# A change to a kernel

A Trainium2 kernel in raw Bass. Each change is traced through the code before it is run; then its result is given, and at the end why.

## The inputs

The reference program's inputs, by name, type and shape:

~~~text
x: float32 [64, 32, 256]
itok_B_0_7: int32 [64]
fside_8xS_0: float32 [8, 32]
itok_B_0_15: int32 [64]
L0_cond_weights: float32 [8, 32, 32]
L0_ffn_U: float32 [8, 256, 64]
L0_ffn_V: float32 [8, 64, 256]
L0_ffn_W1: float32 [256, 256]
L0_ffn_b1: float32 [256]
L0_ffn_W2: float32 [256, 8]
L0_ffn_b2: float32 [8]
L1_cond_W: float32 [16, 256, 256]
L1_cond_b: float32 [16, 256]
L1_ffn_gate_w: float32 [64, 256]
L1_ffn_w_gate: float32 [64, 176, 256]
L1_ffn_w_up: float32 [64, 176, 256]
L1_ffn_w_down: float32 [64, 256, 176]
L1_ffn_sh_gate: float32 [352, 256]
L1_ffn_sh_up: float32 [352, 256]
L1_ffn_sh_down: float32 [256, 352]
~~~

## The kernel

This version passes the check below. Parts that the changes do not touch are left out, as marked.

~~~python
from contextlib import ExitStack
import concourse.bass as bass
from concourse import mybir
F32 = mybir.dt.float32
BF16 = mybir.dt.bfloat16
I32 = mybir.dt.int32
U32 = mybir.dt.uint32
ALU = mybir.AluOpType
ACT = mybir.ActivationFunctionType
AX = mybir.AxisListType
P = 128
B, S, D = 64, 32, 256
N = B * S
NS0, NS1 = 8, 16
K0, R0 = 8, 64
E, TOPK, F, FS = 64, 6, 176, 352
CAP = 2 * ((N * TOPK + E - 1) // E)
DC = D // P
G = 4
GT = N // G
TG = GT // P
TT = N // P
BG = B // G
BT = P // S
KR = K0 * R0
KC = KR // P
TJ = CAP // P
H = P // 2
SPACED = CAP + H
SLOTS = E * SPACED
RW = 272
TOK, WGT, EID = D, D + 1, D + 1 + TOPK
QP = 32
K3 = 3 * QP
SR = 8
UN = 8
FR, FT = P, F - P
CU = 64
# ... lines 39 to 50 stand in the diff
    with ctx:
        def sb(name, shape, dt=F32):
# ... lines 53 to 59 stand in the diff
        tri = sb("tri", [P, P], BF16)
# ... lines 61 to 70 stand in the diff
        blank = sb("blank", [H, RW])
        i_q0 = sb("i_q0", [P, TT], I32)
        f_q0 = sb("f_q0", [P, TT])
        i_b0 = sb("i_b0", [K3, B], I32)
        i_b1 = sb("i_b1", [K3, B], I32)
        f_b0 = sb("f_b0", [K3, B])
        f_b1 = sb("f_b1", [K3, B])
        pm = sb("pm", [K3, 1])
        pa = sb("pa", [K3, 1])
        pb = sb("pb", [K3, 1])
        maskq = sb("maskq", [P, NS0, TT], U32)
        bd = sb("bd", [P, TT, P])
        fs_s = sb("fs_s", [NS0, S])
        fs3 = sb("fs3", [K3, S], BF16)
        fsr = sb("fsr", [NS0, S])
        bias0 = sb("bias0", [K3, B, S], BF16)
        cTs = sb("cTs", [P, G, DC, GT])
        W1s = sb("W1s", [P, DC, D])
# ... lines 89 to 91 left out
        VTs = sb("VTs", [P, DC, KR])
        UTs = sb("UTs", [P, KC, D])
        cbs = sb("cbs", [NS1, D])
        cbr = sb("cbr", [NS1, D])
        cb3 = sb("cb3", [K3, D], BF16)
        ohb = sb("ohb", [K3, B, S], BF16)
        cw = sb("cw", [P, BG, DC, D])
        gTs = sb("gTs", [P, DC, E])
        sgus = sb("sgus", [P, DC, 2, FS])
        sds = sb("sds", [P, len(SCH), D])
        base = sb("base", [P, TT, D])
        x_g = sb("x_g", [P, TG, D])
        xT_g = sb("xT_g", [P, DC, GT])
        h0T = sb("h0T", [P, DC, GT])
        hT = sb("hT", [P, DC, GT])
# ... lines 107 to 112 left out
        spread = sb("spread", [P, 2, GT])
        z = sb("z", [P, KC, GT])
        x1T = sb("x1T", [P, DC, GT])
        ctok = sb("ctok", [P, 2, TG, RW])
        Ls = sb("Ls", [P, TG, E])
        Lm = sb("Lm", [P, TG, E])
# ... lines 119 to 127 left out
        sa = sb("sa", [P, TG * E])
        sc = sb("sc", [P, TG * E])
        slf = sb("slf", [P, TOPK, TG])
        sli = sb("sli", [P, 2, TOPK, TG], I32)
        sil = sb("sil", [P, len(SCH), GT])
        hs = sb("hs", [P, len(SCH), GT])
        wall = hs[:, 0, 0:NS0 * S].rearrange("p (n s) -> p n s", s=S)
# ... lines 135 to 144 stand in the diff
        onesf = sb("onesf", [P, E])
        last_wait = sb("last_wait", [P, 2], I32)
        sids = sb("sids", [P, SR, TJ], I32)
# ... lines 148 to 150 left out
        xg = cw_flat[:, 0:UE * TJ * RW].rearrange("p (u j d) -> p u j d", j=TJ, d=RW)
        xgT2 = sb("xgT2", [P, 2, DC, CAP])
        xgT = [xgT2[:, 0, :, :], xgT2[:, 1, :, :]] + [t[:, 0:DC * CAP].rearrange("p (k n) -> p k n", n=CAP) for t in (
            x_g[:, :, :].rearrange("p t d -> p (t d)"), xT_g[:, :, :].rearrange("p k n -> p (k n)"))]
        sg = sb("sg", [P, 2, CAP])
        hh = sb("hh", [P, 2, 2, CAP])
        yo = [t[:, b * TJ * D:(b + 1) * TJ * D].rearrange("p (j d) -> p j d", d=D)
              for t in (sil[:, :, :].rearrange("p c n -> p (c n)"), OH[:, :, :].rearrange("p k n -> p (k n)")) for b in range(2)]
        yin = [cw_flat[:, h * TT * D:(h + 1) * TT * D].rearrange("p (t d) -> p t d", d=D) for h in (1, 0)]
        assert UE * TJ * RW <= TT * D
        bank = [ctx.enter_context(nc.psum_tensor(f"bank{i}", [P, 512], F32)) for i in range(8)]
# ... lines 162 to 164 left out
        def gcol(b, k, lo, n):
            o = k * (FR + CU + FT + FR) + lo
            return wb[b][:, o:o + n]
# ... lines 168 to 170 left out
        def down_first(b): return wb[b][:, WROW - D:WROW]
        s_tick = sem("tick")
        s_const = sem("consts_made")
        s_dve0 = sem("dve_setup")
        s_ids = sem("ids_loaded")
        s_wall = sem("mix_weights_loaded")
# ... lines 177 to 181 left out
        s_mix = sem("mixed_in_psum")
        s_h0 = sem("h0_ready")
        s_hp = sem("hidden_in_psum")
# ... lines 185 to 194 left out
        s_z = sem("z_ready")
        s_up = sem("u_in_psum")
        s_x1 = sem("x1_ready")
# ... lines 198 to 204 stand in the diff
        s_cp = sem("cond_rows_in_psum")
        s_cta = sem("cond_rows_ready_scalar")
        s_ctv = sem("cond_rows_ready_vector")
# ... lines 208 to 216 left out
        s_rkr = sem("rank_read")
        s_pair = sem("slots_ready")
# ... lines 219 to 222 left out
        s_hs = sem("shared_hidden_ready")
        s_sdp = sem("shared_down_in_psum")
        s_sb = sem("shared_added")
# ... lines 226 to 232 stand in the diff
        s_xp = sem("tokensT_in_psum")
        s_xs = sem("tokensT_ready_scalar")
# ... lines 235 to 239 left out
        s_ys = sem("rows_ready_scalar")
        s_yv = sem("rows_ready_vector")
        s_acc = [sem(f"rows_added{j}") for j in range(2)]
        s_yin = [[sem(f"sums{j}_loaded{q}") for q in range(G)] for j in range(2)]
        s_wz = sem("short_weights_padded")
        s_fin = sem("output_ready")
        s_out = sem("output_stored")
        def by_pieces(eng, used, work, done):
            with eng.If(used > P):
                work(0, P)
                with eng.If(used > P + H):
                    work(1, P)
                    with eng.If(used > 2 * P):
                        with eng.If(used > 2 * P + H):
                            work(2, P)
                        with eng.Else():
                            work(2, H)
                    with eng.Else():
                        eng.sem_inc(done or s_tick, 16)
                with eng.Else():
                    work(1, H)
                    eng.sem_inc(done or s_tick, 16)
            with eng.Else():
                with eng.If(used > H):
                    work(0, P)
# ... lines 265 to 292 stand in the diff
        block = ctx.enter_context(nc.Block())
# ... lines 294 to 299 stand in the diff
            for q in range(BT):
                sp.dma_start(wall[q * S:(q + 1) * S], w0.rearrange("n c d -> c n d")).then_inc(s_wall, 16)
            sp.dma_start(fs_s[:, :], fs0).then_inc(s_wall, 16)
            sp.dma_start(x_g[:, :, :], x[0:GT, :].rearrange("(t p) d -> p t d", p=P)).then_inc(s_x, 16)
            sp.dma_start(W1s[:, :, :], W1.rearrange("(k p) n -> p k n", p=P)).then_inc(s_w, 16)
            sp.dma_start(b1s[:, :], b1).then_inc(s_w, 16)
            sp.dma_start(W2s[:, :, :], W2.rearrange("(k p) n -> p k n", p=P)).then_inc(s_w, 16)
            sp.dma_start(b2s[:, :], b2.rearrange("(a n) -> a n", a=1).to_broadcast([P, K0])).then_inc(s_w, 16)
            sp.dma_start(VTs[:, :, :], VT.rearrange("(k p) n -> p k n", p=P)).then_inc(s_w, 16)
            sp.dma_start(xT_g[:, :, :], xT[:, 0:GT].rearrange("(k p) n -> p k n", p=P)).then_inc(s_xT, 16)
            sp.dma_start(UTs[:, :, :], UT.rearrange("(k p) n -> p k n", p=P)).then_inc(s_w, 16)
            sp.dma_start(cbs[:, :], cb).then_inc(s_w, 16)
            sp.dma_start(gTs[:, :, :], gT.rearrange("(k p) n -> p k n", p=P)).then_inc(s_w, 16)
            def cond_weights(g, t):
                for q in range(BT):
                    m = t * BT + q
                    which = sp.value_load(i_b1[0:1, g * BG + m:g * BG + m + 1], min_val=0, max_val=NS1 - 1)
# ... lines 317 to 321 left out
            for c, (lo, n) in enumerate(SCH):
                sp.dma_start(sds[0:n, c, :], sd[lo:lo + n, :]).then_inc(s_ws, 16)
            for g in range(G - 1):
                sp.wait_ge(s_mix, 2 * g + 2)
# ... lines 326 to 328 left out
                for t in range(TG):
                    sp.wait_ge(s_cp, TG * g + t + 1)
                    cond_weights(g + 1, t)
            sp.wait_ge(s_wz, 1)
            weights(sp, 0, 0)
            weights(sp, 1, 1)
            sp.wait_ge(s_up, DC * G)
            weights(sp, 2, 2)
# ... lines 337 to 347 stand in the diff
                def load(j, rows):
                    sp.dma_start(xg[0:rows, u % UE, j, :], slots_d[bass.ds(e * SPACED + j * P, rows), :]).then_inc(s_xg[u % UE], 16)
                used = get(USED, e, u)
# ... lines 351 to 373 stand in the diff
                    sp.dma_start(yin[j][:, q * TG:(q + 1) * TG, :], acc[j][q * GT:(q + 1) * GT, :].rearrange("(t p) d -> p t d", p=P))\
                      .then_inc(s_yin[j][q], 16)
            for q in range(G):
                sp.wait_ge(s_fin, q + 1)
                sp.dma_start(out[q * GT:(q + 1) * GT, :].rearrange("(t p) d -> p t d", p=P), base[:, q * TG:(q + 1) * TG, :]).then_inc(s_out, 16)
            sp.wait_ge(s_out, 16 * G)
        @block.gpsimd
        def _(pool):
            pool.sem_inc(s_land, LAND0)
            pool.memset(ident[:, :], 0.0)
            pool.memset(tri[:, :], 1.0)
# ... lines 385 to 391 stand in the diff
            pool.iota(tokid[:, :], [[P, TT]], base=0, channel_multiplier=1).then_inc(s_const, 1)
            pool.wait_ge(s_const, 1)
            pool.affine_select(out=ident[:, :], in_=ident[:, :], compare_op=ALU.not_equal, fill=1.0, base=0,
                               pattern=[[-1, P]], channel_multiplier=1)
            pool.affine_select(out=tri[:, :], in_=tri[:, :], compare_op=ALU.is_gt, fill=0.0, base=0,
                               pattern=[[1, P]], channel_multiplier=-1).then_inc(s_const, 1)
            selv = sel[:, :].rearrange("p (k r) -> p k r", r=R0)
            pool.affine_select(out=selv, in_=selv, compare_op=ALU.is_ge, fill=0.0, base=0,
                               pattern=[[-3, K0], [0, R0]], channel_multiplier=1)
            pool.iota(blank[:, TOK:TOK + 1].bitcast(I32), [[0, 1]], base=N, channel_multiplier=1).then_inc(s_const, 1)
            pool.wait_ge(s_const, 3)
# ... lines 403 to 412 stand in the diff
            pool.wait_ge(s_x1, 2)
            pool.wait_ge(s_const, 5)
            for j in range(2):
                pool.dma_start(acc[j].rearrange("(p r) d -> p r d", p=P),
                               zrow[:, :].unsqueeze(1).to_broadcast([P, N // P, D])).then_inc(s_acc[j], 16)
            for g in range(G):
                if g:
                    pool.wait_ge(s_scat[(g - 1) % 2], ((g - 1) // 2 + 1) * 16 * TOPK * TG)
                pool.wait_ge(s_pair, g + 1)
                for t in range(TG):
                    for k in range(TOPK):
                        pool.indirect_dma_start(slots_d, bass.IndirectOffsetOnAxis(sli[:, g % 2, k, t:t + 1], 0),
# ... lines 425 to 431 stand in the diff
                        pool.wait_ge(s_ys, 2 * e + 3)
                        pool.sem_inc(s_tick, 1)
                    if j == 2:
                        pool.wait_ge(s_yv, e + 2)
                        pool.sem_inc(s_tick, 1)
                    pool.indirect_dma_start(acc[u % 2], bass.IndirectOffsetOnAxis(sids[0:rows, u % SR, j:j + 1], 0),
                                            yo[u % UE][0:rows, j, :], None, bounds_check=N - 1, oob_is_err=False, compute_op=ALU.add).then_inc(s_acc[u % 2], 16)
                used, landed = get(USED, e, u), pool.value_load(facts[0:1, LANDED, bass.ds(e, 1)], min_val=16, max_val=16 * (TJ * E + TJ))
                pool.wait_ge(s_acc[u % 2], landed)
                pool.sem_inc(s_land, 1)
                pool.wait_ge(s_ys, 2 * e + 2)
# ... lines 443 to 451 stand in the diff
                pool.sem_inc(s_land, 1)
        @block.scalar
        def _(act):
            act.sem_inc(s_ys, 1)
            def hidden(g):
                act.wait_ge(s_mix, 2 * g + 1)
                act.activation(h0T[:, 0, :], bank[0][:, :], ACT.Copy).then_inc(s_h0, 1)
                for c in range(DC):
                    act.wait_ge(s_hp, 2 * g + 1 + c)
                    act.activation(hT[:, c, :], bank[2 + c][:, :], ACT.Relu, bias=b1s[:, c:c + 1]).then_inc(s_h, 1)
            def group(g):
# ... lines 463 to 466 left out
                for c in range(KC):
# ... lines 468 to 470 left out
                    act.activation(spread[:, c % 2, :], bank[2 + c % 2][:, :], ACT.Copy).then_inc(s_spr, 1)
                for h in range(2):
                    act.wait_ge(s_x1p, 2 * g + h + 1)
                    act.activation(base[:, g * TG + 2 * h:g * TG + 2 * h + 2, :],
                                   bank[4 + h][:, :].rearrange("p (t d) -> p t d", d=D), ACT.Copy).then_inc(s_base, 1)
                if g >= 2:
                    act.wait_ge(s_scat[g % 2], (g // 2) * 16 * TOPK * TG)
                for t in (0, 2):
                    act.wait_ge(s_cp, TG * g + t + 1)
                    act.activation(ctok[:, g % 2, t, 0:D], bank[COND[t]][:, 0:D], ACT.Copy).then_inc(s_cta, 1)
# ... lines 481 to 483 left out
                act.activation(Lm[:, :, :], Lm[:, :, :], ACT.Exp).then_inc(s_m8e, 1)
                act.activation(v8m[:, :, :], v8m[:, :, :], ACT.Exp).then_inc(s_m8e, 1)
                if g < G - 1:
                    hidden(g + 1)
            hidden(0)
            for g in range(G):
                group(g)
            for g in range(G):
                for c, (lo, n) in enumerate(SCH):
                    act.wait_ge(s_sh, len(SCH) * g + c + 1)
                    if g:
# ... lines 495 to 501 stand in the diff
                act.activation(sg[:, 0, :], bank[2][:, 0:CAP], ACT.Silu).then_inc(s_sg, 1)
                act.wait_ge(s_gu, 3 * e + 2)
                act.activation(sg[0:FT, 1, :], bank[4][0:FT, 0:CAP], ACT.Silu).then_inc(s_sg, 1)
                if not first:
# ... lines 506 to 522 stand in the diff
            v = nc.vector
            links = [0]
            def link(ins):
                links[0] += 1
                ins.then_inc(s_v, 1)
                dve.wait_ge(s_v, links[0])
            def mixed(g):
                dve.wait_ge(s_mix, 2 * g + 2)
# ... lines 531 to 536 stand in the diff
            v.memset(cb3[:, :], 0.0)
            v.memset(bd[:, :, :], 0.0)
            dve.wait_ge(s_const, 1)
            v.tensor_copy(iota64[:, :], iota_i[:, :])
            v.tensor_copy(e_off[:, :], e_off_i[:, :])
            link(v.tensor_copy(pcol[:, :], pcol_i[:, :]))
            v.tensor_scalar(pa[:, :], pcol[0:K3, :], float(QP), float(-QP), ALU.is_ge, ALU.mult)
            link(v.tensor_scalar(pb[:, :], pcol[0:K3, :], float(2 * QP), float(-QP), ALU.is_ge, ALU.mult))
            link(v.tensor_tensor(pa[:, :], pa[:, :], pb[:, :], ALU.add))
            v.tensor_tensor(pm[:, :], pa[:, :], pcol[0:K3, :], ALU.add)
            dve.wait_ge(s_ids, 48)
# ... lines 548 to 572 stand in the diff
            link(v.tensor_tensor(cbr[:, :], cbs[:, :], cb3[0:NS1, :], ALU.subtract))
            link(v.tensor_copy(cb3[QP:QP + NS1, :], cbr[:, :]))
            link(v.tensor_copy(cbs[:, :], cb3[QP:QP + NS1, :]))
            link(v.tensor_tensor(cbr[:, :], cbr[:, :], cbs[:, :], ALU.subtract))
            v.tensor_copy(cb3[2 * QP:2 * QP + NS1, :], cbr[:, :]).then_inc(s_cb3, 1)
            def shared_hidden(g, c):
                n = SCH[c][1]
                dve.wait_ge(s_sil, len(SCH) * g + c + 1)
                v.tensor_tensor(hs[0:n, c, :], sil[0:n, c, :], bank[GUB[c] + 1][0:n, :], ALU.mult).then_inc(s_hs, 1)
            def shared_add(g):
                for h in range(2):
                    dve.wait_ge(s_sdp, 2 * g + h + 1)
                    rows2 = base[:, g * TG + 2 * h:g * TG + 2 * h + 2, :]
                    v.tensor_tensor(rows2, rows2, bank[7 - h][:, :].rearrange("p (t d) -> p t d", d=D), ALU.add).then_inc(s_sb, 1)
            def slots_of_choices(g):
                link(v.tensor_tensor(sc[:, :], sc[:, :], sa[:, :], ALU.add))
                link(v.tensor_tensor(OH[:, :, :], OH[:, :, :], sc[:, :].unsqueeze(1).to_broadcast([P, TOPK, TG * E]), ALU.mult))
                link(v.reduce_sum(slf[:, :, :], OH[:, :, :].rearrange("p k (t e) -> p k t e", e=E), AX.X))
                v.tensor_copy(sli[:, g % 2, :, :], slf[:, :, :]).then_inc(s_pair, 1)
            def group(g):
                last_group = g == G - 1
                dve.wait_ge(s_lp, g + 1)
                link(v.tensor_tensor(lg[:, :, :], bank[0][:, 0:TG * K0].rearrange("p (t k) -> p t k", k=K0),
                                     b2s[:, :].unsqueeze(1).to_broadcast([P, TG, K0]), ALU.add))
                link(v.reduce_max(lgm[:, :], lg[:, :, :], AX.X))
                v.tensor_tensor(lg[:, :, :], lg[:, :, :], lgm[:, :].unsqueeze(2).to_broadcast([P, TG, K0]),
                                ALU.subtract).then_inc(s_e, 1)
# ... lines 600 to 602 left out
                link(v.tensor_tensor(alp[:, :, :], alp[:, :, :], lgm[:, :].unsqueeze(2).to_broadcast([P, TG, K0]), ALU.mult))
                link(v.tensor_copy(als[:, :, :, 0], alp[:, :, :]))
                link(v.tensor_tensor(alr[:, :, :], alp[:, :, :], als[:, :, :, 0], ALU.subtract))
                link(v.tensor_copy(als[:, :, :, 1], alr[:, :, :]))
                link(v.tensor_tensor(alr[:, :, :], alr[:, :, :], als[:, :, :, 1], ALU.subtract))
                v.tensor_copy(als[:, :, :, 2], alr[:, :, :]).then_inc(s_al, 1)
                for c in range(KC):
                    dve.wait_ge(s_vx, KC * g + c + 1)
                    dve.wait_ge(s_spr, KC * g + c + 1)
                    v.tensor_tensor(z[:, c, :], spread[:, c % 2, :], bank[4 + c][:, :], ALU.mult).then_inc(s_z, 1)
                dve.wait_ge(s_xT, 16 * g + 16)
                for c in range(DC):
                    dve.wait_ge(s_up, DC * g + c + 1)
                    v.tensor_tensor(x1T[:, c, :], xT_g[:, c, :], bank[c][:, :], ALU.add).then_inc(s_x1, 1)
# ... lines 617 to 620 left out
                for t in (1, 3):
                    dve.wait_ge(s_cp, TG * g + t + 1)
                    v.tensor_copy(ctok[:, g % 2, t, 0:D], bank[COND[t]][:, 0:D]).then_inc(s_ctv, 1)
# ... lines 624 to 632 left out
                v.tensor_tensor(v8m[:, :, :], v8[:, :, :], v8[:, :, 0:1].to_broadcast([P, TG, 8]), ALU.subtract).then_inc(s_m8, 1)
                for t in range(TG):
                    last = v.max_index(i8[:, t, :], v8[:, t, :], Ls[:, t, :])
# ... lines 636 to 640 left out
                for k in range(TOPK):
                    last = v.tensor_tensor(OH[:, k, :].rearrange("p (t e) -> p t e", e=E),
                                           iota64[:, :].unsqueeze(1).to_broadcast([P, TG, E]),
                                           i8f[:, :, k:k + 1].to_broadcast([P, TG, E]), ALU.is_equal)
                link(last)
                with nc.allow_low_precision(reason="counts up to 16 are exact"):
                    link(v.reduce_sum(M[:, :], OH[:, :, :].rearrange("p k n -> p n k"), AX.X))
                    for t in range(TG):
                        last = v.tensor_tensor(mc[:, t + 1, :], mc[:, t, :], M[:, t * E:(t + 1) * E], ALU.add)
# ... lines 650 to 656 left out
                link(v.reduce_sum(zs[:, :], Lm[:, :, :], AX.X))
                link(v.reciprocal(zs[:, :], zs[:, :]))
                link(v.tensor_tensor(v8m[:, :, :], v8m[:, :, :], zs[:, :].unsqueeze(2).to_broadcast([P, TG, 8]), ALU.mult))
                link(v.reduce_sum(s6[:, :], v8m[:, :, 0:TOPK], AX.X))
                link(v.tensor_scalar(s6[:, :], s6[:, :], 1e-20, None, ALU.add))
                link(v.reciprocal(s6[:, :], s6[:, :]))
                v.tensor_copy(ctok[:, g % 2, :, EID:EID + TOPK], i8f[:, :, 0:TOPK])
                v.tensor_tensor(ctok[:, g % 2, :, WGT:WGT + TOPK], v8m[:, :, 0:TOPK],
                                s6[:, :].unsqueeze(2).to_broadcast([P, TG, TOPK]), ALU.mult)
                if last_group:
                    shared_hidden(0, 2)
# ... lines 668 to 676 stand in the diff
                    slots_of_choices(g)
            for g in range(G):
                group(g)
            steps = [1]
            def flink(ins):
                steps[0] += 1
# ... lines 683 to 700 stand in the diff
                for c in range(len(SCH)):
# ... lines 702 to 708 stand in the diff
                    dve.wait_ge(s_land, LAND0 + e - 6)
# ... lines 710 to 716 stand in the diff
                dve.wait_ge(s_wk, e + 1)
# ... lines 718 to 724 stand in the diff
            def step(e, u, first=False):
                dve.wait_ge(s_gu, 3 * e + 2)
                dve.wait_ge(s_sg, 2 * e + 2)
                v.tensor_tensor(hh[0:FT, u % 2, 1, :], sg[0:FT, 1, :], bank[4][CU:CU + FT, 0:CAP], ALU.mult).then_inc(s_hh, 1)
                dve.wait_ge(s_gu, 3 * e + 3)
                v.tensor_tensor(hh[:, u % 2, 0, :], sg[:, 0, :], bank[3][:, 0:CAP], ALU.mult).then_inc(s_hh, 1)
                if not first:
                    rows_out(e - 1, u - 1)
                if not (isinstance(e, int) and e >= E - 2):
                    tokens(e + 2, u + 2)
                    slots(e + 2, u + 2)
            dve.wait_ge(s_hz, 1)
            tokens(0, 0)
# ... lines 738 to 744 stand in the diff
                    dve.wait_ge(s_yin[j][q], 16)
                    if j:
                        dve.wait_ge(s_cv, q + 1)
                    part = base[:, q * TG:(q + 1) * TG, :]
                    v.tensor_tensor(part, part, yin[j][:, q * TG:(q + 1) * TG, :], ALU.add).then_inc(s_fin if j else s_cv, 1)
# ... lines 750 to 757 stand in the diff
                    last = mm(bank[4 + o][:, :], VTs[:, c, o * P:(o + 1) * P], h0T[:, c, :], start=c == 0, stop=c == DC - 1)
                last.then_inc(s_vx, 1)
            def mix(g):
                pe.wait_ge(s_x, 16 * g + 16)
                for c in range(DC):
                    mm(bank[c][:, :], onesb[0:K3, :], bias0[:, g * BG:(g + 1) * BG, :].rearrange("p b s -> p (b s)"),
                       start=True, stop=False)
                    for t in range(TG):
                        last = mm(bank[c][:, t * P:(t + 1) * P], x_g[:, t, c * P:(c + 1) * P], bd[:, g * TG + t, :],
                                  start=False, stop=t == TG - 1)
                    last.then_inc(s_mix, 1)
# ... lines 769 to 771 left out
                for o in range(DC):
                    for c in range(DC):
                        last = mm(bank[2 + o][:, :], W1s[:, c, o * P:(o + 1) * P], h0T[:, c, :], start=c == 0, stop=c == DC - 1)
                    last.then_inc(s_hp, 1)
                vx(0)
            def group(g):
                last_group = g == G - 1
                pe.wait_ge(s_h, 2 * g + 2)
                for t in range(TG):
                    for c in range(DC):
                        last = mm(bank[0][:, t * K0:(t + 1) * K0], hT[:, c, t * P:(t + 1) * P], W2s[:, c, :],
                                  start=c == 0, stop=c == DC - 1)
                last.then_inc(s_lp, 1)
                for o in range(1, KC - 1):
                    if o == 2 and g:
                        pe.wait_ge(s_rkr, g)
# ... lines 788 to 794 left out
                def spread_alpha(c):
                    if c >= 2:
                        pe.wait_ge(s_spr, KC * g + c - 1)
                    mm(bank[2 + c % 2][:, :], sel[:, c * P:(c + 1) * P], alT[:, :], start=True, stop=True).then_inc(s_sp, 1)
# ... lines 799 to 815 left out
                def cond(t):
                    o = bank[COND[t]]
                    pe.wait_ge(s_cw[t], 16 * BT * (g + 1))
# ... lines 819 to 825 left out
                    last.then_inc(s_cp, 1)
# ... lines 827 to 851 left out
                if not last_group:
                    if g == 0:
                        pe.wait_ge(s_bias0, 2)
                        pe.wait_ge(s_dve0, 2)
# ... lines 856 to 864 left out
                if last_group:
                    last = mm(bank[6][:, 0:E], onesb[:, :], mc[:, TG, :], start=True, stop=True)
                last.then_inc(s_rk, 1)
            def shared_chunk(g, s_):
                lo, n = SCH[s_]
# ... lines 870 to 874 left out
                for a in range(2):
                    for c in range(DC):
                        last = mm(bank[GUB[s_] + a][0:n, :], sgus[:, c, a, lo:lo + n], cTs[:, g, c, :],
                                  start=c == 0, stop=c == DC - 1)
                last.then_inc(s_sh, 1)
            def shared_down(g):
                pe.wait_ge(s_hs, len(SCH) * (g + 1))
                for t in range(TG):
# ... lines 883 to 886 left out
                    for s_, (lo, n) in enumerate(SCH):
                        last = mm(bank[7 - t // 2][:, (t % 2) * D:(t % 2 + 1) * D], hs[0:n, s_, t * P:(t + 1) * P], sds[0:n, s_, :],
# ... lines 889 to 892 left out
            for g in range(G):
# ... lines 894 to 897 left out
            for g in range(1, G):
                shared_chunk(g, 1)
                shared_chunk(g, 2)
# ... lines 901 to 907 stand in the diff
                used = get(USED, e, u)
                pe.wait_ge(s_xg[u % UE], (16 * TJ // UE) * (e - u % UE + UE))
                if u:
# ... lines 911 to 933 stand in the diff
                if not first:
                    pe.wait_ge(s_hh, 2 * e)
                pe.sem_inc(s_tick, 1)
                def gate_up(n):
                    for o, w, m in ((2, g_first, FR), (4, rest, CU + FT), (3, u_first, FR)):
                        for c in range(DC):
                            ins = mm(bank[o][0:m, 0:n], w(b, c), xgT[u % UE][:, c, 0:n], start=c == 0, stop=c == DC - 1)
                        ins.then_inc(s_gu, 1)
                def by_widths(widths):
                    if len(widths) == 1:
                        gate_up(widths[0])
                        return
                    mid = len(widths) // 2
                    with pe.If(used > widths[mid - 1]):
                        by_widths(widths[mid:])
                    with pe.Else():
                        by_widths(widths[:mid])
                by_widths(WIDTHS)
                if not first:
                    down(e - 1, u - 1)
                if not (isinstance(e, int) and e >= E - 2):
                    tokens(e + 2, u + 2)
# ... lines 956 to 963 stand in the diff
                pe.wait_ge(s_ys, 2 * e + 1)
                pe.wait_ge(s_yv, e + 1)
                pe.sem_inc(s_tick, 1)
                with pe.If(used > P):
                    tile(0).then_inc(s_dp, 1)
                    with pe.If(used > 2 * P):
                        tile(2)
                    with pe.Else():
                        pe.sem_inc(s_tick, 1)
                    tile(1).then_inc(s_dp, 1)
                with pe.Else():
                    tile(0).then_inc(s_dp, 2)
            pe.wait_ge(s_flags, 2)
            pe.sem_inc(s_tick, 1)
# ... lines 978 to 984 stand in the diff
           L0_ffn_W2, L0_ffn_b2, L1_cond_W, L1_cond_b, L1_ffn_gate_w, L1_ffn_w_gate, L1_ffn_w_up, L1_ffn_w_down,
           L1_ffn_sh_gate, L1_ffn_sh_up, L1_ffn_sh_down):
# ... lines 987 to 989 left out
    x2 = np.asarray(x).reshape(N, D)
    ids0, ids1 = np.asarray(itok_B_0_7), np.asarray(itok_B_0_15)
    def packed(w_gate, w_up, w_down):
# ... lines 993 to 995 left out
        gu = np.concatenate([g, gap, u[..., FR:], u[..., :FR]], axis=3).reshape(E, P, WROW - D)
# ... lines 997 to 999 left out
    arrays = {
        "x": x2, "xT": x2.T,
        "idq0": np.repeat(ids0.reshape(TT, BT).T, S, axis=0),
        "idb0": ids0.reshape(1, B),
        "idb1": ids1.reshape(1, B),
        "w0": L0_cond_weights, "fs0": fside_8xS_0,
        "W1": L0_ffn_W1, "b1": np.asarray(L0_ffn_b1).reshape(DC, P).T, "W2": L0_ffn_W2, "b2": L0_ffn_b2,
        "VT": np.asarray(L0_ffn_V).reshape(KR, D).T,
        "UT": np.asarray(L0_ffn_U).transpose(0, 2, 1).reshape(KR, D),
# ... lines 1009 to 1015 left out
    for name in IN:
        a = np.ascontiguousarray(arrays[name])
        arrays[name] = a
        aps.append(nc.dram_tensor(f"in_{name}", a.shape, mybir.dt.from_np(a.dtype), kind="ExternalInput").ap())
# ... lines 1020 to 1023 left out
~~~

## The check

Each version is built for the chip and then run in the instruction-level simulator with its race detector on. The run must end, and the outputs must be finite and agree with the reference within bounds. A version can fail by a data race, a semaphore race, a deadlock, NaN or inf, wrong values, a read of memory that it has not written, or a refusal by the build. The simulator fills memory that was never written with NaN and refuses most reads of bytes that still belong to an earlier tile.

## Change 1, to the kernel above

~~~diff
--- before.py
+++ after.py
@@ -39,12 +39,12 @@
 WROW = DC * (FR + CU + FT + FR) + D
 SCH = [(0, P), (P, P), (2 * P, FS - 2 * P)]
 UE = 4
-UL = 16
-ULD = 8
-AHEAD = 1
+NW = 12
+UL = 8
+E1 = E + UL
+WIDTHS = [160, 224, 288, CAP]
 USED, UNUSED, LANDED = range(3)
 READ = 4
-WIDTHS = [128, 160, 192, 224, 256, 320, CAP]
 assert TJ * P == CAP and G * GT == N
 def program(nc, x, xT, idq0, idb0, idb1, w0, fs0, W1, b1, W2, b2, VT, UT, cW, cb, gT, wblk, wdt, sgu, sd, out):
     ctx = ExitStack()
@@ -53,7 +53,7 @@
             return ctx.enter_context(nc.sbuf_tensor(name, shape, dt))
         def sem(name):
             return ctx.enter_context(nc.semaphore(name))
-        slots_d = nc.dram_tensor("slot_rows", [SLOTS, RW], F32).ap()
+        slots_d = nc.dram_tensor("slot_rows", [E1 * SPACED, RW], F32).ap()
         acc = [nc.dram_tensor(f"acc{j}", [N, D], F32).ap() for j in range(2)]
         ident = sb("ident", [P, P])
         identb = sb("identb", [P, P], BF16)
@@ -61,10 +61,10 @@
         onesb = sb("onesb", [P, P], BF16)
         sel = sb("sel", [3 * K0, KR], BF16)
         iota64 = sb("iota64", [P, E])
-        e_off = sb("e_off", [P, E])
+        e_off = sb("e_off", [P, E1])
         pcol = sb("pcol", [P, 1])
         iota_i = sb("iota_i", [P, E], I32)
-        e_off_i = sb("e_off_i", [P, E], I32)
+        e_off_i = sb("e_off_i", [P, E1], I32)
         pcol_i = sb("pcol_i", [P, 1], I32)
         tokid = sb("tokid", [P, TT], I32)
         zrow = sb("zrow", [P, D])
@@ -135,10 +135,13 @@
         gath0 = sil[:, 0, 0:TT * S].rearrange("p (t s) -> p t s", s=S)
         wb2 = sb("wb2", [P, 2, WROW])
         wt4 = sb("wt4", [P, UE, D])
-        wb = [wb2[:, 0, :], wb2[:, 1, :]] + [t[:, :, :].rearrange("p k n -> p (k n)")[:, 0:WROW] for t in (h0T, hT)]
-        wt = [wt4[:, i, :] for i in range(UE)]
-        facts = sb("facts", [P, 3, E], I32)
-        unused = sb("unused", [P, E])
+        wt_more = sb("wt_more", [P, 2, D])
+        flat = [t[:, :, :].rearrange("p k n -> p (k n)") for t in (h0T, hT, VTs, UTs, x1T, spread, bd, z)]
+        wb = [wb2[:, 0, :], wb2[:, 1, :]] + [t[:, 0:WROW] for t in flat] + [t[:, t.shape[1] // 2:t.shape[1] // 2 + WROW] for t in flat[-2:]]
+        wt_later = [W1s[:, 0, :], W1s[:, 1, :]] + [t[:, :, :].rearrange("p t e -> p (t e)") for t in (Ls, Lm)] + [sa[:, :], sc[:, :], wt_more[:, 0, :], wt_more[:, 1, :]]
+        wt = [wt4[:, i, :] for i in range(UE)] + wt_later
+        facts = sb("facts", [P, 3, E1], I32)
+        unused = sb("unused", [P, E1])
         tiles_f = sb("tiles_f", [P, E])
         seen = sb("seen", [P, E])
         fl = sb("fl", [P, E])
@@ -198,7 +201,6 @@
         s_x1p = sem("x1_rows_in_psum")
         s_base = sem("base_ready")
         s_cw = [sem(f"cond_weights_loaded{t}") for t in range(TG)]
-        s_fs3 = sem("bias0_parts_made")
         s_bias0 = sem("bias0_ready")
         s_hz = sem("hidden_zeroed")
         s_cb3 = sem("bias1_parts_made")
@@ -226,7 +228,7 @@
         s_flags = sem("flags_ready")
         s_land = sem("rows_landed")
         s_fl = sem("flags_chain")
-        s_wb = [sem(f"expert_weights_loaded{i}") for i in range(UE)]
+        s_wb = [sem(f"expert_weights_loaded{i}") for i in range(NW)]
         s_ids2 = sem("slot_ids_copied")
         s_wk = sem("slot_weights_masked")
         s_xg = [sem(f"expert_rows_loaded{i}") for i in range(UE)]
@@ -265,28 +267,25 @@
                 with eng.Else():
                     work(0, H)
                 eng.sem_inc(done or s_tick, 32)
-        def notes(eng, shift=1, ul=UL):
+        def notes(eng):
             known = {}
             def get(what, e, u):
                 lead = u % READ
                 if (what, u - lead) not in known:
+                    for old in [k for k in known if k[0] == what and k[1] < u - 3 * READ]:
+                        del known[old]
                     known[what, u - lead] = nc.values_load_multi_w_load_instructions(
                         facts[0:1, what, bass.ds(e - lead, READ)], engines=[eng.engine],
                         skip_runtime_bounds_check_because="a count of rows clamped to 1 to CAP, or a row number clamped to the table by the minimum with CAP")[1]
                 return known[what, u - lead][lead]
-            def start(e, u):
-                if u == ((E // ul - 1) * ul + shift if isinstance(e, int) else shift):
-                    known.clear()
-            return get, start
-        def all_steps(eng, step, shift=1, ul=UL):
-            for e in range(shift):
-                step(e, e, first=True)
-            loops = E // ul - 1
-            with eng.Fori(0, loops) as i:
-                for u in range(shift, ul + shift):
-                    step(i * ul + u, u)
-            for e in range(loops * ul + shift, E):
-                step(e, e)
+            return get
+        def all_steps(step):
+            for e in range(E):
+                step(e, e, first=e == 0)
+        def in_rounds(eng, step):
+            with eng.Fori(0, E // UL) as i:
+                for u in range(UL):
+                    step(i * UL + u, u)
         def weights(eng, e, b):
             eng.dma_start(wb[b], wblk[bass.ds(e, 1), :, :].rearrange("a p n -> p (a n)")).then_inc(s_wb[b], 16)
             eng.dma_start(wt[b][0:FT], wdt[bass.ds(e, 1), :, :].rearrange("a p n -> p (a n)")).then_inc(s_wb[b], 16)
@@ -294,6 +293,8 @@
         LAND0 = 6
         @block.sync
         def _(sp):
+            sp.sem_inc(s_xp, 2 * UE)
+            sp.sem_inc(s_ids2, 2 * UE)
             sp.dma_start(i_q0[:, :], idq0).then_inc(s_ids, 16)
             sp.dma_start(i_b0[:, :], idb0.to_broadcast([K3, B])).then_inc(s_ids, 16)
             sp.dma_start(i_b1[:, :], idb1.to_broadcast([K3, B])).then_inc(s_ids, 16)
@@ -337,11 +338,16 @@
             weights(sp, 3, 3)
             sp.wait_ge(s_const, 3)
             sp.wait_ge(s_flags, 2)
-            get, start = notes(sp, 0, ULD)
+            get = notes(sp)
             def fill(e, u):
                 sp.dma_start(slots_d[bass.ds(get(UNUSED, e, u), H), :], blank[:, :]).then_inc(s_unused[u % UN], 16)
-            for e in range(UE + 3 + AHEAD):
+            for e in range(UL):
                 fill(e, e)
+            sp.wait_ge(s_wz, 2)
+            sp.wait_ge(s_mix, DC * G)
+            sp.wait_ge(s_cp, TG * G)
+            for e in range(UE, NW):
+                weights(sp, e, e)
             for q in range(2):
                 sp.wait_ge(s_scat[q], 16 * TOPK * TG * G // 2)
             def loads(e, u):
@@ -351,23 +357,13 @@
                 sp.wait_ge(s_unused[u % UN], (16 // UN) * (e - u % UN + UN))
                 sp.sem_inc(s_tick, 1)
                 by_pieces(sp, used, load, s_xg[u % UE])
-            def rows_free(e):
+            def step(e, u):
+                fill(e + UL, u + UL)
                 sp.wait_ge(s_xp, 2 * e + 2)
                 sp.wait_ge(s_ids2, 2 * e + 2)
                 sp.sem_inc(s_tick, 1)
-            for e in range(UE):
-                loads(e, e)
-            for e in range(3):
-                rows_free(e)
-                loads(e + UE, e + UE)
-            def step(e, u):
-                start(e, u)
-                if not (isinstance(e, int) and e >= E - UE - 3):
-                    if not (isinstance(e, int) and e >= E - UE - 3 - AHEAD):
-                        fill(e + UE + 3 + AHEAD, u + UE + 3 + AHEAD)
-                    rows_free(e + 3)
-                    loads(e + UE + 3, u + UE + 3)
-            all_steps(sp, step, 0, ULD)
+                loads(e, u)
+            in_rounds(sp, step)
             for j in range(2):
                 sp.wait_ge(s_land, LAND0 + E + 1 + j)
                 for q in range(G):
@@ -385,7 +381,7 @@
             pool.memset(sel[:, :], 1.0)
             pool.memset(onesb[:, :], 1.0)
             pool.memset(blank[:, :], 0.0)
-            pool.iota(e_off_i[:, :], [[SPACED, E]], base=0, channel_multiplier=0)
+            pool.iota(e_off_i[:, :], [[SPACED, E1]], base=0, channel_multiplier=0)
             pool.iota(iota_i[:, :], [[1, E]], base=0, channel_multiplier=0)
             pool.memset(onesf[:, :], 1.0)
             pool.iota(pcol_i[:, :], [[0, 1]], base=0, channel_multiplier=1)
@@ -403,10 +399,7 @@
             pool.affine_select(out=selv, in_=selv, compare_op=ALU.is_ge, fill=0.0, base=2,
                                pattern=[[3, K0], [0, R0]], channel_multiplier=-1)
             pool.tensor_copy(identb[:, :], ident[:, :]).then_inc(s_const, 1)
-            pool.wait_ge(s_fs3, 1)
-            for lo, hi in ((0, BG), (BG, B)):
-                pool.tensor_tensor(bias0[:, lo:hi, :], f_b0[:, lo:hi].unsqueeze(2).to_broadcast([K3, hi - lo, S]),
-                                   fs3[:, :].unsqueeze(1).to_broadcast([K3, hi - lo, S]), ALU.mult).then_inc(s_bias0, 1)
+            pool.wait_ge(s_dve0, 1)
             pool.memset(zrow[:, :], 0.0).then_inc(s_const, 1)
             pool.memset(wt4[:, :, :], 0.0).then_inc(s_wz, 1)
             pool.memset(hh[:, :, :, :], 0.0).then_inc(s_hz, 1)
@@ -425,7 +418,7 @@
                                                 ctok[:, g % 2, t, :], None, bounds_check=SLOTS - 1, oob_is_err=False)\
                             .then_inc(s_scat[g % 2], 16)
             pool.wait_ge(s_flags, 3)
-            get, start = notes(pool, 0, ULD)
+            get = notes(pool)
             def scatters(e, u):
                 def scatter(j, rows):
                     if j == 1:
@@ -443,9 +436,8 @@
                 pool.sem_inc(s_tick, 1)
                 by_pieces(pool, used, scatter, None)
             def step(e, u):
-                start(e, u)
                 scatters(e, u)
-            all_steps(pool, step, 0, ULD)
+            in_rounds(pool, step)
             landed = [pool.value_load(last_wait[0:1, j:j + 1], min_val=1, max_val=16 * (TJ * E + TJ)) for j in range(2)]
             for j in range(2):
                 pool.wait_ge(s_acc[j], landed[j])
@@ -495,7 +487,7 @@
                         act.wait_ge(s_hs, len(SCH) * (g - 1) + c + 1)
                     act.activation(sil[0:n, c, :], bank[GUB[c]][0:n, :], ACT.Silu).then_inc(s_sil, 1)
             def tokens(e, u):
-                act.wait_ge(s_xp, 2 * e + 1)
+                act.wait_ge(s_xp, 2 * (e + UE) + 1)
                 act.activation(xgT[u % UE][:, 0, :], bank[0][:, 0:CAP], ACT.Copy).then_inc(s_xs, 1)
             def step(e, u, first=False):
                 act.wait_ge(s_gu, 3 * e + 1)
@@ -506,17 +498,17 @@
                     rows_out(e - 1, u - 1)
                 if not (isinstance(e, int) and e >= E - 2):
                     tokens(e + 2, u + 2)
-                if not first and not (isinstance(e, int) and e - 1 >= E - UE):
-                    weights(act, e - 1 + UE, (u - 1) % UE)
+                if not first and e - 1 < E - NW:
+                    weights(act, e - 1 + NW, (u - 1) % NW)
             def rows_out(e, u):
-                act.wait_ge(s_ids2, 2 * e + 2)
+                act.wait_ge(s_ids2, 2 * (e + UE) + 2)
                 act.wait_ge(s_land, LAND0 + e - 1)
                 for j in range(2):
                     act.wait_ge(s_dp, 2 * e + 1 + j)
                     act.activation(yo[u % UE][:, j, :], bank[5 + j][:, 0:D], ACT.Copy, scale=wcol[:, u % SR, j:j + 1]).then_inc(s_ys, 1)
             tokens(0, 0)
             tokens(1, 1)
-            all_steps(act, step)
+            all_steps(step)
             rows_out(E - 1, E - 1)
         @block.vector
         def _(dve):
@@ -531,6 +523,7 @@
                 v.tensor_copy(h0T[:, 1, :], bank[1][:, :]).then_inc(s_h0, 1)
             dve.sem_inc(s_yv, 1)
             v.memset(mc[:, :, :], 0.0)
+            v.memset(unused[:, :], 0.0)
             v.memset(ctok[:, :, :, EID + TOPK:RW], 0.0)
             v.memset(gath0[:, :, :], 0.0)
             v.memset(fs3[:, :], 0.0)
@@ -548,25 +541,31 @@
             v.tensor_copy(f_q0[:, :], i_q0[:, :])
             v.tensor_copy(f_b1[:, :], i_b1[:, :])
             link(v.tensor_copy(f_b0[:, :], i_b0[:, :]))
-            link(v.tensor_scalar(f_b0[:, :], f_b0[:, :], pm[:, 0:1], None, ALU.is_equal))
-            dve.wait_ge(s_wall, 16 * (BT + 1))
-            link(v.tensor_copy(fs3[0:NS0, :], fs_s[:, :]))
-            link(v.tensor_tensor(fsr[:, :], fs_s[:, :], fs3[0:NS0, :], ALU.subtract))
-            link(v.tensor_copy(fs3[QP:QP + NS0, :], fsr[:, :]))
-            link(v.tensor_copy(fs_s[:, :], fs3[QP:QP + NS0, :]))
-            link(v.tensor_tensor(fsr[:, :], fsr[:, :], fs_s[:, :], ALU.subtract))
-            v.tensor_copy(fs3[2 * QP:2 * QP + NS0, :], fsr[:, :]).then_inc(s_fs3, 1)
             for n in range(NS0):
                 last = v.tensor_scalar(maskq[:, n, :], f_q0[:, :], float(n), None, ALU.is_equal)
-            link(last)
-            for lo, hi in ((0, TG), (TG, TT)):
+            last = link(v.tensor_scalar(f_b0[:, :], f_b0[:, :], pm[:, 0:1], None, ALU.is_equal))
+            dve.wait_ge(s_wall, 16 * (BT + 1))
+            def mixing(lo, hi):
                 for n in range(NS0):
                     link(v.copy_predicated(gath0[:, lo:hi, :], maskq[:, n, lo:hi].unsqueeze(2).to_broadcast([P, hi - lo, S]),
                                            wall[:, n, :].unsqueeze(1).to_broadcast([P, hi - lo, S])))
                 for q in range(BT):
                     last = v.tensor_copy(bd[q * S:(q + 1) * S, lo:hi, q * S:(q + 1) * S], gath0[q * S:(q + 1) * S, lo:hi, :])
                 last.then_inc(s_dve0, 1)
+            def biases(lo, hi):
+                v.tensor_tensor(bias0[:, lo:hi, :], f_b0[:, lo:hi].unsqueeze(2).to_broadcast([K3, hi - lo, S]),
+                                fs3[:, :].unsqueeze(1).to_broadcast([K3, hi - lo, S]), ALU.mult).then_inc(s_bias0, 1)
+            link(v.tensor_copy(fs3[0:NS0, :], fs_s[:, :]))
+            link(v.tensor_tensor(fsr[:, :], fs_s[:, :], fs3[0:NS0, :], ALU.subtract))
+            link(v.tensor_copy(fs3[QP:QP + NS0, :], fsr[:, :]))
+            link(v.tensor_copy(fs_s[:, :], fs3[QP:QP + NS0, :]))
+            link(v.tensor_tensor(fsr[:, :], fsr[:, :], fs_s[:, :], ALU.subtract))
+            link(v.tensor_copy(fs3[2 * QP:2 * QP + NS0, :], fsr[:, :]))
+            biases(0, BG)
+            mixing(0, TG)
             mixed(0)
+            mixing(TG, TT)
+            biases(BG, B)
             v.tensor_scalar(ohb[:, :, :], f_b1[:, :].unsqueeze(2).to_broadcast([K3, B, S]), pm[:, 0:1], None, ALU.is_equal)
             dve.wait_ge(s_w, 16 * 8)
             link(v.tensor_copy(cb3[0:NS1, :], cbs[:, :]))
@@ -668,9 +667,9 @@
                 dve.wait_ge(s_rk, g + 1)
                 v.tensor_scalar(sa[:, :], bank[6][:, TG * E:2 * TG * E], float(CAP), float(SLOTS), ALU.is_ge, ALU.mult)
                 v.tensor_tensor(sc[:, :].rearrange("p (t e) -> p t e", e=E), bank[6][:, TG * E:2 * TG * E].rearrange("p (t e) -> p t e", e=E),
-                                e_off[:, :].unsqueeze(1).to_broadcast([P, TG, E]), ALU.add).then_inc(s_rkr, 1)
+                                e_off[:, 0:E].unsqueeze(1).to_broadcast([P, TG, E]), ALU.add).then_inc(s_rkr, 1)
                 if last_group:
-                    last = v.tensor_scalar(unused[:, :], bank[6][:, 0:E], float(CAP), None, ALU.min)
+                    last = v.tensor_scalar(unused[:, 0:E], bank[6][:, 0:E], float(CAP), None, ALU.min)
                     last.then_inc(s_fl, 1)
                 dve.wait_ge(s_rkr, g + 1)
                 if last_group:
@@ -683,18 +682,23 @@
                 ins.then_inc(s_fl, 1)
                 dve.wait_ge(s_fl, steps[0])
             dve.wait_ge(s_fl, 1)
-            v.tensor_scalar(facts[:, USED, :], unused[:, :], 1.0, None, ALU.max).then_inc(s_flags, 1)
+            v.tensor_scalar(facts[:, USED, 0:E], unused[:, 0:E], 1.0, None, ALU.max).then_inc(s_flags, 1)
             v.tensor_tensor(facts[:, UNUSED, :], unused[:, :], e_off[:, :], ALU.add).then_inc(s_flags, 1)
-            v.tensor_scalar(fl[:, :], unused[:, :], P + 0.5, None, ALU.is_ge)
-            flink(v.tensor_scalar(tiles_f[:, :], unused[:, :], 2 * P + 0.5, None, ALU.is_ge))
+            v.tensor_scalar(fl[:, :], unused[:, 0:E], P + 0.5, None, ALU.is_ge)
+            flink(v.tensor_scalar(tiles_f[:, :], unused[:, 0:E], 2 * P + 0.5, None, ALU.is_ge))
             flink(v.tensor_tensor(tiles_f[:, :], tiles_f[:, :], fl[:, :], ALU.add))
             flink(v.tensor_scalar(tiles_f[:, :], tiles_f[:, :], 1.0, None, ALU.add))
             for u in range(2):
                 last = v.tensor_tensor_scan(seen[:, u:E:2], onesf[:, 0:E:2], tiles_f[:, u:E:2], 0.0, ALU.mult, ALU.add)
             flink(last)
             flink(v.tensor_tensor(fl[:, :], seen[:, :], tiles_f[:, :], ALU.subtract))
-            v.tensor_scalar(facts[:, LANDED, :], fl[:, :], 16.0, 16.0, ALU.mult, ALU.add)
+            v.tensor_scalar(facts[:, LANDED, 0:E], fl[:, :], 16.0, 16.0, ALU.mult, ALU.add)
             v.tensor_scalar(last_wait[:, :], seen[:, E - 2:E], 16.0, 16.0, ALU.mult, ALU.add).then_inc(s_flags, 1)
+            dve.wait_ge(s_hp, DC * G)
+            dve.wait_ge(s_pair, G)
+            for t in wt_later:
+                last = v.memset(t, 0.0)
+            last.then_inc(s_wz, 1)
             dve.wait_ge(s_base, 2 * G)
             shared_add(0)
             for g in range(1, G):
@@ -702,7 +706,7 @@
                     shared_hidden(g, c)
                 shared_add(g)
             def tokens(e, u):
-                dve.wait_ge(s_xp, 2 * e + 2)
+                dve.wait_ge(s_xp, 2 * (e + UE) + 2)
                 v.tensor_copy(xgT[u % UE][:, 1, :], bank[1][:, 0:CAP]).then_inc(s_xv, 1)
             def slots(e, u):
                 if not (isinstance(e, int) and e < SR):
@@ -710,7 +714,7 @@
                     dve.sem_inc(s_tick, 1)
                 v.tensor_copy(sids[:, u % SR, :], xg[:, u % UE, :, TOK].bitcast(I32)).then_inc(s_ids2, 1)
                 if u:
-                    dve.wait_ge(s_ids2, 2 * e + 1)
+                    dve.wait_ge(s_ids2, 2 * (e + UE) + 1)
                     dve.sem_inc(s_tick, 1)
                 v.scalar_tensor_tensor(wk[:, :, :], xg[:, u % UE, :, EID:EID + TOPK], iota64[:, bass.ds(e, 1)],
                                        xg[:, u % UE, :, WGT:WGT + TOPK], ALU.is_equal, ALU.mult).then_inc(s_wk, 1)
@@ -718,7 +722,7 @@
                 dve.sem_inc(s_tick, 1)
                 v.reduce_sum(wcol[:, u % SR, :], wk[:, :, :], AX.X).then_inc(s_ids2, 1)
             def rows_out(e, u):
-                dve.wait_ge(s_ids2, 2 * e + 2)
+                dve.wait_ge(s_ids2, 2 * (e + UE) + 2)
                 dve.wait_ge(s_land, LAND0 + e - 1)
                 dve.wait_ge(s_dp, 2 * e + 2)
                 v.tensor_scalar(yo[u % UE][:, 2, :], bank[7][:, 0:D], wcol[:, u % SR, 2:3], None, ALU.mult).then_inc(s_yv, 1)
@@ -738,7 +742,7 @@
             slots(0, 0)
             tokens(1, 1)
             slots(1, 1)
-            all_steps(dve, step)
+            all_steps(step)
             rows_out(E - 1, E - 1)
             for j in range(2):
                 for q in range(G):
@@ -750,8 +754,8 @@
         @block.tensor
         def _(pe):
             mm, tr = nc.tensor.matmul, nc.tensor.transpose
+            pe.wait_ge(s_bias0, 1)
             pe.wait_ge(s_dve0, 1)
-            pe.wait_ge(s_bias0, 1)
             pe.wait_ge(s_const, 4)
             def vx(o):
                 for c in range(DC):
@@ -901,7 +905,7 @@
                 if g < G - 1:
                     shared_chunk(g + 1, 0)
                 shared_down(g)
-            get, start = notes(pe)
+            get = notes(pe)
             def tokens(e, u):
                 def turn(c, j):
                     return tr(bank[c][:, j * P:(j + 1) * P], xg[:, u % UE, j, c * P:(c + 1) * P], ident[:, :])
@@ -911,23 +915,18 @@
                     pe.wait_ge(s_xs, e)
                     pe.wait_ge(s_xv, e)
                 pe.sem_inc(s_tick, 1)
-                with pe.If(used > P):
-                    with pe.If(used > 2 * P):
-                        for c in range(DC):
-                            turn(c, 2)
-                    with pe.Else():
-                        pe.sem_inc(s_tick, 1)
+                with pe.If(used > 2 * P):
                     for c in range(DC):
-                        turn(c, 0)
-                        turn(c, 1).then_inc(s_xp, 1)
+                        turn(c, 2)
                 with pe.Else():
-                    for c in range(DC):
-                        turn(c, 0).then_inc(s_xp, 1)
+                    pe.sem_inc(s_tick, 1)
+                for c in range(DC):
+                    turn(c, 0)
+                    turn(c, 1).then_inc(s_xp, 1)
             def step(e, u, first=False):
-                b = u % UE
-                start(e, u)
+                b = u % NW
                 used = get(USED, e, u)
-                pe.wait_ge(s_wb[b], (32 // UE) * (e - b + UE))
+                pe.wait_ge(s_wb[b], 32 * (e // NW + 1))
                 if isinstance(e, int) and e == E - 1:
                     pe.wait_ge(s_xs, e + 1)
                     pe.wait_ge(s_xv, e + 1)
@@ -956,8 +955,8 @@
             def down(e, u):
                 def tile(j):
                     o = bank[5 + j][:, 0:D]
-                    mm(o, hh[:, u % 2, 0, j * P:(j + 1) * P], down_first(u % UE), start=True, stop=False)
-                    return mm(o, hh[:, u % 2, 1, j * P:(j + 1) * P], wt[u % UE], start=False, stop=True)
+                    mm(o, hh[:, u % 2, 0, j * P:(j + 1) * P], down_first(u % NW), start=True, stop=False)
+                    return mm(o, hh[:, u % 2, 1, j * P:(j + 1) * P], wt[u % NW], start=False, stop=True)
                 used = get(USED, e, u)
                 if u == E - 1:
                     pe.wait_ge(s_hh, 2 * e + 2)
@@ -978,7 +977,7 @@
             tokens(0, 0)
             tokens(1, 1)
             pe.wait_ge(s_sb, 2 * G)
-            all_steps(pe, step)
+            all_steps(step)
             down(E - 1, E - 1)
 IN = ["x", "xT", "idq0", "idb0", "idb1", "w0", "fs0", "W1", "b1", "W2", "b2", "VT", "UT", "cW", "cb", "gT", "wblk", "wdt", "sgu", "sd"]
 def kernel(x, itok_B_0_7, fside_8xS_0, itok_B_0_15, L0_cond_weights, L0_ffn_U, L0_ffn_V, L0_ffn_W1, L0_ffn_b1,
~~~

### Trace

1. Hunks in order.
   - Constants: `NW = 12`, `UL = 8`, `E1 = 72`, four `WIDTHS`. `slots_d`, `e_off`, `facts` and `unused` grow to 72 experts.
   - `wb` and `wt` get 12 entries over old buffers, plus `wt_more`. `s_fs3` goes, and `s_wb` has 12 semaphores.
   - `notes` prunes old keys. `all_steps` unrolls 64 steps, and `in_rounds` loops 8 by 8.
   - SP presets `s_xp` and `s_ids2` to 8, fills 8 blanks, loads weights 4 to 11, and has a new `step`.
   - Pool: the bias products move to DVE, with a wait on `s_dve0`; scatters run in rounds.
   - ACT and DVE: `+ UE` offsets, weights 12 ahead, new memsets raising `s_wz`, bias and mixing reordered.
   - PE: always two transposes per chunk, `b = u % NW`, new `s_wb` count.

2. Sizes of the aliases. `WROW` = 2*(128+64+48+128)+256 = 992. `h0T`, `hT`, `VTs`, `UTs`, `x1T` and `spread` hold 1024 each. `bd` and `z` hold 2048, so their halves run 1024 to 2016. That makes 2+8+2 = 12 entries. `wt` is 4+8 = 12, each 256 wide. Growth in SBUF is `wt_more` (2 KiB) and a few 32-byte tails; the total cannot be formed.

3. Do weight loads 4 to 11 overwrite live data? `VTs`, `UTs`, `z` and `spread` are finished once `s_up` reaches DC*G = 8. `bd` is finished by `s_mix` 8. `x1T` is read for cond, covered by `s_cp` 16. Its other visible use, the rows in `s_x1p`, precedes ACT's last `ctok` copies. Those feed the ranking behind `sp.wait_ge(s_flags, 2)`. The exact PE lines are left out, but that chain orders them.

4. The padding of `wt_later`: DVE waits `s_hp` 8 (last read of `W1s`) and its own `s_pair` 4 (after the last use of `sa` and `sc`), then memsets all eight. SP waits `s_wz` 2 before the DMAs. Could `sp.wait_ge(s_wz, 1)` be met by DVE's increment instead of Pool's? `s_pair` 4 needs ACT's group 2, which waits `s_scat[0]`. Those scatters follow the `wt4` memset in Pool's queue, so Pool's increment comes first by that chain, though only through Pool program order.

5. Weight ring. ACT at e=1 loads expert 12 into slot 0 after `rows_out(0)` waited `s_dp` 2. PE at e=12 waits 32*(1+1) = 64. The last load is expert 63 at e=52, into slot 3; PE at e=63 waits 32*6 = 192, and slot 3 has 3, 15, 27, 39, 51, 63 = 6 loads. Each refill starts only after PE waited for the former load, so no ambiguity.

6. Preset semaphores. SP load e waits `s_xp` 2e+2. With 8 preset, e=0 to 3 pass at once; e=4 needs 10, which is tokens(0) done. ACT's first wait is 2*4+1 = 9. `s_ids2` behaves the same. PE's first `s_xp` increment follows SP's load, hence SP's preset. At e=63 the need is 128, and tokens(59) gives 8+120 = 128. Balanced.

7. Bias and mixing on DVE. `fs3` is linked before `biases(0, BG)`. `mixed(0)` waits `s_mix` 2, which needs `s_bias0` 1, `s_dve0` 1, `s_const` 4, all earlier. Pool's new wait `s_dve0` 1 sits after `s_const` 4. No cycle. `last = link(...)` yields None but `mixing` assigns its own `last`.

8. PE tokens: `turn(c, 1)` now runs when `used` is at most 128, where j=1 of `xg` was not loaded. Those bytes alias `cw_flat`, filled by cond weights before, so they are finite. Column 128 upward is never scattered in that case, and `tile(1)` is not run.

9. Register keys in rounds. SP outside the loop knows UNUSED 0 and 4; inside it asks for UNUSED 8, 12 and USED 0, 4, all loaded inside. `facts` at e+8 reaches 71, inside 72. The tail of `unused` is zeroed, and blank rows for experts 64 to 71 land in the enlarged `slots_d`. Sound.

10. Semaphores `s_unused`, `UN = 8`. Before the loop, `fill(e, e)` for e=0..7 gives each of the eight one DMA of 16. Then `step(0, 0)` runs `fill(8, 8)`, whose increment goes to `s_unused[8 % 8]` = `s_unused[0]`. Only afterwards does `loads(0, 0)` wait `s_unused[0]` for (16//8)*(0-0+8) = 16.
    Is fill 0 known complete when fill 8 is issued? The waits between are `s_wz`, `s_mix`, `s_cp`, `s_scat`, `s_xp`, `s_ids2`. None is raised by fill 0, and no wait on `s_unused` occurs.
    Hence two DMAs may be in flight on one semaphore, and the wait at 16 can be met by a mix of their engine completions. The Trainium skill (DMA: Bandwidth & Descriptors) states exactly this case: a wait can pass before the first DMA landed, because the later one fills the count. It also gives no order between DMAs through one queue.

11. Does the old order share it? There a step did `fill(e+8)` and then `loads(e+7)`. Fill e+8 uses the semaphore of expert e, and `loads(e)` had already waited for fill e. The new step fills e+8 before `loads(e)`, so the earlier wait no longer precedes.

12. Middle trip, e=24: fill(32) goes out on `s_unused[0]`, then the wait is 2*(24+8) = 64. Issued so far are fills 0, 8, 16, 24, 32 = 80, with fill 24 never waited alone. Last trip, e=56: fill(64) is issued, then the wait is 128 while 144 is issued. Every step has this order of fill and wait. The consequence would also be a load of slot rows racing with the blank write of the same rows.

13. Remaining places. Pool's scatter rounds use `s_acc[u % 2]` and `yo[u % UE]`, both periodic in 8. `s_xg` needs 12*(e - u%4 + 4), and 48 per expert arrives through `by_pieces`, with the previous load consumed through `s_xp`. No second fault.

14. Weighing: in each of the 64 steps the second fill is issued before the `s_unused` wait. It is structural rather than timing dependent, though an actual early pass needs slow completions. The forecast is that the race detector stops at the first `s_unused` wait with a semaphore race; the unordered read of the blank rows is its consequence. `s_wz` shared by Pool and DVE is a weaker candidate of the same kind.

Verdict before the run: it fails with a semaphore race (chance of passing: 14 in 100).

### Result

The version failed with a semaphore race.

~~~text
SemaphoreRace: DVE (I-4553) increments semaphore 204:short_weights_padded from 1 to 2 and is not ordered after SP (I-998)'s wait for it >= 1, which can be met by Pool (I-1903) (incremented it to 1) and also by this update: on hardware the wait may pass after either.
~~~

## Trying a fix

Steps 4 and 14 suspected `s_wz`, semaphore 204, but step 4 excused it. Pool (I-1903) raises it to 1 after padding `wt4`; SP (I-998) waits for 1. The change adds DVE (I-4553), raising it to 2 after padding `wt_later`. Pool's memset is ordered before that increment, but an increment is the end of an instruction: nothing printed makes DVE's follow SP's wait, nor, as the message shows, Pool's completed increment. Here DVE gets a semaphore of its own for its padding. The same slip stands in SP's new `step`: `fill(e + UL, u + UL)` raises `s_unused[u % UN]` before `loads(e, u)` waits there for fill e, as step 10 found. Issuing the fill after the loads puts that increment behind the wait.

~~~diff
--- before.py
+++ after.py
@@ -245,4 +245,5 @@
         s_yin = [[sem(f"sums{j}_loaded{q}") for q in range(G)] for j in range(2)]
         s_wz = sem("short_weights_padded")
+        s_wzl = sem("later_short_weights_padded")
         s_fin = sem("output_ready")
         s_out = sem("output_stored")
@@ -344,5 +345,5 @@
             for e in range(UL):
                 fill(e, e)
-            sp.wait_ge(s_wz, 2)
+            sp.wait_ge(s_wzl, 1)
             sp.wait_ge(s_mix, DC * G)
             sp.wait_ge(s_cp, TG * G)
@@ -359,9 +360,9 @@
                 by_pieces(sp, used, load, s_xg[u % UE])
             def step(e, u):
-                fill(e + UL, u + UL)
                 sp.wait_ge(s_xp, 2 * e + 2)
                 sp.wait_ge(s_ids2, 2 * e + 2)
                 sp.sem_inc(s_tick, 1)
                 loads(e, u)
+                fill(e + UL, u + UL)
             in_rounds(sp, step)
             for j in range(2):
@@ -699,5 +700,5 @@
             for t in wt_later:
                 last = v.memset(t, 0.0)
-            last.then_inc(s_wz, 1)
+            last.then_inc(s_wzl, 1)
             dve.wait_ge(s_base, 2 * G)
             shared_add(0)
~~~

Each padding semaphore gets one increment and one count. At step e, `s_unused[u % UN]` has received e // 8 + 1 fills when SP waits for that many times 16, and the next fill follows the wait. Fills 64 to 71 are still never waited for. One more semaphore is used, within the 256 on the core, of which some are reserved, if the left-out total allows. A hidden fault in the buffers reused for weights, or in the preset counts, is the main risk; the printed orderings look sound. Chance of passing: 66 in 100.

The patched version passed the check.

The run confirms that the patched version passes; it was not run on a chip. A semaphore per padding cures the reported race without adding order. Moving the fill cures the `s_unused` race by the code, but no run tested that hunk alone; it gives up issuing each fill ahead of that step's loads. "Pool's memset is ordered before that increment" holds for its issue through Pool's queue, not for its completed increment.

## Why change 1 failed

A wait for at least a count names no writer. An increment that it did not count is safe when ordered after the wait, or after the increments that the wait counted. Before change 1 `s_wz` had only Pool's increment, so no second one could arrive. On `s_unused`, the old step had always waited for an expert's fill before it issued the next fill on the same semaphore.

On a chip this wait is likely harmless. DVE's increment needs `s_lp` 4, which needs `s_h` 8 from `hidden(3)`. That follows ACT's group 2 and its wait for group 0's scatters, which Pool issues after the `wt4` memset. The Trainium skill ("TensorE: Matmul & The Clock Gate") calls GPSIMD strict FIFO per Q7 core but gives no barrier across cores, so the chain is strong rather than absolute.

The `s_unused` order is a separate hazard that the message does not report. It could harm a chip (not run).

The trace in hindsight. The kind of failure was right, but the cause ranked first was not the one reported. Step 4 came nearest: it saw both writers of `s_wz`, then accepted Pool program order as enough, without asking whether Pool's increment had completed or SP's wait had passed.

Step 14 is false in "the race detector stops at the first `s_unused` wait". It reported `s_wz`, which the step called "a weaker candidate".

The `s_unused` numbers recount: 16 needed with 32 possible at the first trip, 64 against 80, and 128 against 144.

Step 3's "Those feed the ranking" rested on left-out lines.

Step 10 is false in one detail: it lists `s_xp` and `s_ids2` among the waits between fill 0 and fill 8, but in the failing `step` both come after `fill(e + UL, u + UL)`. Its conclusion does not depend on them. Step 13's "No second fault" is false as well, since the reported `s_wz` race is a fault beside the one on `s_unused`.

To carry over. When a change adds or moves an increment of a semaphore that has a wait, check that an increment which the wait does not count is ordered after that wait has passed or after the completed increments that the wait counts. This holds whether the increments come from two engines or from two DMAs of one queue; program order on one engine's queue alone may show only that an instruction was issued.
